# Gather index path reworked: GpSimd gathers unrolled to read SRC and IDX3 in place, index staging on the sync engine dropped

A Trainium2 kernel in raw Bass, reviewed for correctness before it was run.

## The reference

~~~python
import numpy as np
import jax
import jax.numpy as jnp
def _softmax(x, axis=-1):
    return jax.nn.softmax(x, axis=axis)
def _gelu(x):
    return jax.nn.gelu(x, approximate=True)
def _silu(x):
    return jax.nn.silu(x)
def _sigmoid(x):
    return jax.nn.sigmoid(x)
def _layernorm(x, axis=-1, eps=1e-05):
    m = jnp.mean(x, axis=axis, keepdims=True)
    v = jnp.var(x, axis=axis, keepdims=True)
    return (x - m) / jnp.sqrt(v + eps)
def _scatter_add(tgt, idx, src, axis=0):
    return tgt.at[idx].add(src)
def _segment_sum(src, seg, n):
    return jax.ops.segment_sum(src, seg, n)
kernel_name = 'mk_gnn_resnorm_d4_gnn_r8_1d918b'
def setup_inputs(seed: int=0):
    np.random.seed(seed)
    _w = jnp.asarray
    def _rec_inputs():
        import jax
        import jax.numpy as jnp
        _gk = jax.random.key(seed)
        x = -0.000202 + 1 * jax.random.normal(jax.random.fold_in(_gk, 1), (12500, 64), jnp.float32)
        src = jax.random.randint(jax.random.fold_in(_gk, 2), (200000,), 0, 12500, jnp.int32)
        dst = jax.random.randint(jax.random.fold_in(_gk, 3), (200000,), 0, 12500, jnp.int32)
        _o = jnp.argsort(dst, stable=True)
        src = src[_o]
        dst = dst[_o]
        edge_attr_32 = 0.000216709 + 1.00012 * jax.random.normal(jax.random.fold_in(_gk, 12), (200000, 32), jnp.float32)
        edge_type_16 = jax.random.randint(jax.random.fold_in(_gk, 14), (200000,), 0, 16, jnp.int32)
        return (x, src, dst, edge_attr_32, edge_type_16)
    x, src, dst, edge_attr_32, edge_type_16 = _rec_inputs()
    def _L0_gnn_setup():
        import jax, jax.numpy as jnp
        import numpy as np
        N_NODES = 12500
        N_EDGES = 200000
        IN_DIM = 64
        HIDDEN = 256
        OUT_DIM = 64
        key = jax.random.key(seed)
        ks = jax.random.split(key, 6)
        x = jax.random.normal(ks[0], (N_NODES, IN_DIM), dtype=jnp.float32)
        edge_index = jax.random.randint(ks[1], (2, N_EDGES), 0, N_NODES, dtype=jnp.int64)
        W1 = jax.random.normal(ks[2], (IN_DIM, HIDDEN), dtype=jnp.float32) / np.sqrt(IN_DIM)
        b1 = jnp.zeros((HIDDEN,), dtype=jnp.float32)
        W2 = jax.random.normal(ks[3], (HIDDEN, OUT_DIM), dtype=jnp.float32) / np.sqrt(HIDDEN)
        b2 = jnp.zeros((OUT_DIM,), dtype=jnp.float32)
        return {'x': x, 'edge_index': edge_index, 'W1': W1, 'b1': b1, 'W2': W2, 'b2': b2}
    _L0_gnn_all = _L0_gnn_setup()
    _L0_gnn_in = {k: v for k, v in _L0_gnn_all.items() if k in ('W1', 'b1', 'W2', 'b2')}
    del _L0_gnn_all
    def _L1_gnn_setup():
        import jax, jax.numpy as jnp
        import numpy as np
        N_NODES = 6250
        N_EDGES = 100000
        D_NODE = 64
        D_EDGE = 32
        D_HID = 128
        def _mlp(x, W1, b1, W2, b2):
            return jax.nn.relu(x @ W1 + b1) @ W2 + b2
        key = jax.random.key(seed)
        ks = jax.random.split(key, 12)
        inp = {'nodes': jax.random.normal(ks[0], (N_NODES, D_NODE), dtype=jnp.float32), 'row': jax.random.randint(ks[1], (N_EDGES,), 0, N_NODES, dtype=jnp.int32), 'col': jax.random.randint(ks[2], (N_EDGES,), 0, N_NODES, dtype=jnp.int32), 'edge_features': jax.random.normal(ks[3], (N_EDGES, D_EDGE), dtype=jnp.float32)}
        d_in_msg = 2 * D_NODE + D_EDGE
        inp['mW1'] = jax.random.normal(ks[4], (d_in_msg, D_HID), dtype=jnp.float32) / np.sqrt(d_in_msg)
        inp['mb1'] = jnp.zeros((D_HID,), dtype=jnp.float32)
        inp['mW2'] = jax.random.normal(ks[5], (D_HID, D_NODE), dtype=jnp.float32) / np.sqrt(D_HID)
        inp['mb2'] = jnp.zeros((D_NODE,), dtype=jnp.float32)
        d_in_upd = 2 * D_NODE
        inp['uW1'] = jax.random.normal(ks[6], (d_in_upd, D_HID), dtype=jnp.float32) / np.sqrt(d_in_upd)
        inp['ub1'] = jnp.zeros((D_HID,), dtype=jnp.float32)
        inp['uW2'] = jax.random.normal(ks[7], (D_HID, D_NODE), dtype=jnp.float32) / np.sqrt(D_HID)
        inp['ub2'] = jnp.zeros((D_NODE,), dtype=jnp.float32)
        return inp
    _L1_gnn_all = _L1_gnn_setup()
    _L1_gnn_in = {k: v for k, v in _L1_gnn_all.items() if k in ('mW1', 'mb1', 'mW2', 'mb2', 'uW1', 'ub1', 'uW2', 'ub2')}
    del _L1_gnn_all
    def _L2_gnn_setup():
        import jax, jax.numpy as jnp
        import numpy as np
        N, E = (12500, 200000)
        D_IN, D_HID, D_OUT = (64, 128, 64)
        BN_EPS = 1e-05
        L2_EPS = 1e-12
        def _xavier(key, shape):
            fan_in, fan_out = (shape[0], shape[1])
            a = np.sqrt(6.0 / (fan_in + fan_out)).astype(np.float32)
            return jax.random.uniform(key, shape, jnp.float32, -a, a)
        def _l2norm(h):
            n = jnp.sqrt(jnp.sum(h * h, axis=-1, keepdims=True))
            return h / jnp.maximum(n, L2_EPS)
        def _sage_mean(h, src, dst, Wl, Wr, b):
            msg = h[src]
            agg = jax.ops.segment_sum(msg, dst, num_segments=N)
            cnt = jax.ops.segment_sum(jnp.ones((src.shape[0], 1), h.dtype), dst, num_segments=N)
            mean = agg / jnp.maximum(cnt, 1.0)
            out = mean @ Wl + b + h @ Wr
            return _l2norm(out)
        key = jax.random.key(seed)
        ks = jax.random.split(key, 8)
        x = jax.random.normal(ks[0], (N, D_IN), jnp.float32)
        edge_index = jax.random.randint(ks[1], (2, E), 0, N)
        return dict(x=x, edge_index=edge_index, Wl1=_xavier(ks[2], (D_IN, D_HID)), Wr1=_xavier(ks[3], (D_IN, D_HID)), b1=jnp.zeros((D_HID,), jnp.float32), gamma1=jnp.ones((D_HID,), jnp.float32), beta1=jnp.zeros((D_HID,), jnp.float32), Wl2=_xavier(ks[4], (D_HID, D_OUT)), Wr2=_xavier(ks[5], (D_HID, D_OUT)), b2=jnp.zeros((D_OUT,), jnp.float32))
    _L2_gnn_all = _L2_gnn_setup()
    _L2_gnn_in = {k: v for k, v in _L2_gnn_all.items() if k in ('Wl1', 'Wr1', 'b1', 'gamma1', 'beta1', 'Wl2', 'Wr2', 'b2')}
    del _L2_gnn_all
    def _L3_gnn_setup():
        import jax, jax.numpy as jnp
        import numpy as np
        N_NODES = 6250
        N_EDGES = 100000
        D_IN = 64
        D_OUT = 64
        NUM_RELS = 16
        key = jax.random.key(seed)
        k1, k2, k3, k4, k5 = jax.random.split(key, 5)
        feat = jax.random.normal(k1, (N_NODES, D_IN), dtype=jnp.float32)
        weight = jax.random.normal(k2, (NUM_RELS, D_IN, D_OUT), dtype=jnp.float32) * 0.05
        src = jax.random.randint(k3, (N_EDGES,), 0, N_NODES, dtype=jnp.int32)
        dst = jax.random.randint(k4, (N_EDGES,), 0, N_NODES, dtype=jnp.int32)
        etypes = jax.random.randint(k5, (N_EDGES,), 0, NUM_RELS, dtype=jnp.int32)
        return {'feat': feat, 'weight': weight, 'src': src, 'dst': dst, 'etypes': etypes}
    _L3_gnn_all = _L3_gnn_setup()
    _L3_gnn_in = {k: v for k, v in _L3_gnn_all.items() if k in ('weight',)}
    del _L3_gnn_all
    return {'x': x, 'src': src, 'dst': dst, 'edge_attr_32': edge_attr_32, 'edge_type_16': edge_type_16, 'L0_gnn_W1': _L0_gnn_in['W1'], 'L0_gnn_b1': _L0_gnn_in['b1'], 'L0_gnn_W2': _L0_gnn_in['W2'], 'L0_gnn_b2': _L0_gnn_in['b2'], 'L1_gnn_mW1': _L1_gnn_in['mW1'], 'L1_gnn_mb1': _L1_gnn_in['mb1'], 'L1_gnn_mW2': _L1_gnn_in['mW2'], 'L1_gnn_mb2': _L1_gnn_in['mb2'], 'L1_gnn_uW1': _L1_gnn_in['uW1'], 'L1_gnn_ub1': _L1_gnn_in['ub1'], 'L1_gnn_uW2': _L1_gnn_in['uW2'], 'L1_gnn_ub2': _L1_gnn_in['ub2'], 'L2_gnn_Wl1': _L2_gnn_in['Wl1'], 'L2_gnn_Wr1': _L2_gnn_in['Wr1'], 'L2_gnn_b1': _L2_gnn_in['b1'], 'L2_gnn_gamma1': _L2_gnn_in['gamma1'], 'L2_gnn_beta1': _L2_gnn_in['beta1'], 'L2_gnn_Wl2': _L2_gnn_in['Wl2'], 'L2_gnn_Wr2': _L2_gnn_in['Wr2'], 'L2_gnn_b2': _L2_gnn_in['b2'], 'L3_gnn_weight': _L3_gnn_in['weight']}
def reference(x, src, dst, edge_attr_32, edge_type_16, L0_gnn_W1, L0_gnn_b1, L0_gnn_W2, L0_gnn_b2, L1_gnn_mW1, L1_gnn_mb1, L1_gnn_mW2, L1_gnn_mb2, L1_gnn_uW1, L1_gnn_ub1, L1_gnn_uW2, L1_gnn_ub2, L2_gnn_Wl1, L2_gnn_Wr1, L2_gnn_b1, L2_gnn_gamma1, L2_gnn_beta1, L2_gnn_Wl2, L2_gnn_Wr2, L2_gnn_b2, L3_gnn_weight):
    import jax
    import jax.numpy as jnp
    def _L0_gnn_ref(x, edge_index, W1, b1, W2, b2):
        import jax, jax.numpy as jnp
        import numpy as np
        N_NODES = 12500
        N_EDGES = 200000
        IN_DIM = 64
        HIDDEN = 256
        OUT_DIM = 64
        src, dst = (edge_index[0], edge_index[1])
        aggr = jax.ops.segment_sum(x[src], dst, num_segments=N_NODES)
        h = x + aggr
        h = jax.nn.elu(h @ W1 + b1)
        return h @ W2 + b2
    def _L1_gnn_ref(nodes, row, col, edge_features, mW1, mb1, mW2, mb2, uW1, ub1, uW2, ub2):
        import jax, jax.numpy as jnp
        import numpy as np
        N_NODES = 6250
        N_EDGES = 100000
        D_NODE = 64
        D_EDGE = 32
        D_HID = 128
        def _mlp(x, W1, b1, W2, b2):
            return jax.nn.relu(x @ W1 + b1) @ W2 + b2
        msg_in = jnp.concatenate([nodes[row], nodes[col], edge_features], axis=-1)
        messages = _mlp(msg_in, mW1, mb1, mW2, mb2)
        aggregated = jax.ops.segment_sum(messages, col, num_segments=nodes.shape[0])
        upd_in = jnp.concatenate([nodes, aggregated], axis=-1)
        return _mlp(upd_in, uW1, ub1, uW2, ub2)
    def _L2_gnn_ref(x, edge_index, Wl1, Wr1, b1, gamma1, beta1, Wl2, Wr2, b2):
        import jax, jax.numpy as jnp
        import numpy as np
        N, E = (12500, 200000)
        D_IN, D_HID, D_OUT = (64, 128, 64)
        BN_EPS = 1e-05
        L2_EPS = 1e-12
        def _xavier(key, shape):
            fan_in, fan_out = (shape[0], shape[1])
            a = np.sqrt(6.0 / (fan_in + fan_out)).astype(np.float32)
            return jax.random.uniform(key, shape, jnp.float32, -a, a)
        def _l2norm(h):
            n = jnp.sqrt(jnp.sum(h * h, axis=-1, keepdims=True))
            return h / jnp.maximum(n, L2_EPS)
        def _sage_mean(h, src, dst, Wl, Wr, b):
            msg = h[src]
            agg = jax.ops.segment_sum(msg, dst, num_segments=N)
            cnt = jax.ops.segment_sum(jnp.ones((src.shape[0], 1), h.dtype), dst, num_segments=N)
            mean = agg / jnp.maximum(cnt, 1.0)
            out = mean @ Wl + b + h @ Wr
            return _l2norm(out)
        src, dst = (edge_index[0], edge_index[1])
        h = _sage_mean(x, src, dst, Wl1, Wr1, b1)
        mu = jnp.mean(h, axis=0)
        var = jnp.mean((h - mu) ** 2, axis=0)
        h = gamma1 * (h - mu) * jax.lax.rsqrt(var + BN_EPS) + beta1
        h = jax.nn.relu(h)
        out = _sage_mean(h, src, dst, Wl2, Wr2, b2)
        out = out + x
        return _l2norm(out)
    def _L3_gnn_ref(feat, weight, src, dst, etypes):
        import jax, jax.numpy as jnp
        import numpy as np
        N_NODES = 6250
        N_EDGES = 100000
        D_IN = 64
        D_OUT = 64
        NUM_RELS = 16
        num_rels = weight.shape[0]
        h_src = feat[src]
        msg = jnp.zeros((h_src.shape[0], weight.shape[2]), dtype=feat.dtype)
        for r in range(num_rels):
            mask = etypes == r
            msg = msg + h_src * mask[:, None].astype(feat.dtype) @ weight[r]
        out = jax.ops.segment_sum(msg, dst, num_segments=feat.shape[0])
        return out
    edge_index = jnp.stack([src, dst])
    x = _layernorm(x + _L0_gnn_ref(x, edge_index, L0_gnn_W1, L0_gnn_b1, L0_gnn_W2, L0_gnn_b2), axis=-1)
    x = _layernorm(x + _L1_gnn_ref(x, src, dst, edge_attr_32, L1_gnn_mW1, L1_gnn_mb1, L1_gnn_mW2, L1_gnn_mb2, L1_gnn_uW1, L1_gnn_ub1, L1_gnn_uW2, L1_gnn_ub2), axis=-1)
    x = _layernorm(x + _L2_gnn_ref(x, edge_index, L2_gnn_Wl1, L2_gnn_Wr1, L2_gnn_b1, L2_gnn_gamma1, L2_gnn_beta1, L2_gnn_Wl2, L2_gnn_Wr2, L2_gnn_b2), axis=-1)
    x = _layernorm(x + _L3_gnn_ref(x, L3_gnn_weight, src, dst, edge_type_16), axis=-1)
    return x
_drawn_inputs = setup_inputs
def setup_inputs(seed=0):
    import zlib
    import numpy as np
    out = dict(_drawn_inputs(seed))
    spreads = {'L0_gnn_b1': (0.0, 0.362),
     'L0_gnn_b2': (0.0, 0.314),
     'L1_gnn_mb1': (0.0, 0.1),
     'L1_gnn_mb2': (0.0, 0.1),
     'L1_gnn_ub1': (0.0, 0.562),
     'L1_gnn_ub2': (0.0, 0.316),
     'L2_gnn_b1': (0.0, 0.8),
     'L2_gnn_gamma1': (1.0, 0.6),
     'L2_gnn_beta1': (0.0, 0.8),
     'L2_gnn_b2': (0.0, 0.8)}
    factors = {'L2_gnn_Wl1': 8.0, 'L2_gnn_Wr1': 7.363, 'L2_gnn_Wl2': 7.964, 'L2_gnn_Wr2': 5.671}
    for name, (base, spread) in spreads.items():
        noise = np.random.default_rng([zlib.crc32(name.encode()), seed]).standard_normal(out[name].shape)
        drawn = base * np.exp(spread * noise) if base else spread * noise
        out[name] = jnp.asarray(drawn.astype(out[name].dtype))
    for name, factor in factors.items():
        out[name] = (out[name] * factor).astype(out[name].dtype)
    return out
~~~

## The kernel before

This version passed the check below.

Parts that the change does not touch are left out, as marked.

~~~python
from contextlib import ExitStack
import concourse.bass as bass
from concourse import mybir
from concourse.alu_op_type import AluOpType as ALU
F32 = mybir.dt.float32
I32 = mybir.dt.int32
I16 = mybir.dt.int16
ACT = mybir.ActivationFunctionType
AX = mybir.AxisListType
N = 12500
E = 200000
D = 64
H = 128
DE = 32
R = 16
P = 128
GROUP = 8
SUPER = GROUP * P
SLOTS = 4
SUPERS = -(-E // (SUPER * SLOTS)) * SLOTS
TURNS = SUPERS // SLOTS
CHUNKS = SUPERS * GROUP
UNIT = 250
HALF = UNIT // 2
UNITS = N // UNIT
WIN = P - DE
NPAD = N + P + 44
LAYERS = 5
LN_EPS = 1e-5
BN_EPS = 1e-5
NORM_FLOOR_SQ = 1e-24
RMAX = bass.bass_isa.ReduceOp.max
SPANS_READY, ROWS_READY, PREP_READY, TABLES_READY = 5, 31, 33, 35
ROWS_OUT = 4 * 16
CHAIN = [6, 4, 4, 12, 4]
def gnn_kernel(nc, x, xT, src_c, dst_c, dst_r, type_c, efT, W1, b1, W2, b2, mW1, mb1, mW2T, mb2,
               uW1, ub1, uW2, ub2, Wl1, Wr1, sb1, gamma, beta, Wl2, Wr2, sb2, Wrel, out):
    ctx = ExitStack()
    with ctx:
        def sb(name, shape, dt=F32):
            return ctx.enter_context(nc.sbuf_tensor(name, shape, dt))
        def sem(name):
            return ctx.enter_context(nc.semaphore(name))
        def dram(name, shape, dt=F32):
            return nc.dram_tensor(name, shape, dt, kind="Internal").ap()
        near_tab = dram("near_tab", [NPAD, H])
        far_tab = dram("far_tab", [N, H])
        x2_tab = dram("x2_tab", [N, D])
        h_tab = dram("h_tab", [N, H])
        rel_tab = dram("rel_tab", [N * R, D])
        dst_rows = dram("dst_rows", [1, (SUPERS + 2) * SUPER], I16)
        X = sb("X", [P, 2 * UNITS, D + 1])
        AGG = sb("AGG", [P, NPAD])
        HT = sb("HT", [P, N])
        INV = sb("INV", [P, 2 * UNITS])
        SRC = sb("SRC", [P, CHUNKS + SLOTS * GROUP], I32)
        IDX3 = sb("IDX3", [P, CHUNKS + SLOTS * GROUP], I32)
        DREL = sb("DREL", [P, SUPERS + 1, GROUP])
        FIRST = sb("FIRST", [P, SUPERS + 2])
        FIRSTP = sb("FIRSTP", [P, SUPERS + 2])
        FIRST_I = sb("FIRST_I", [1, SUPERS + 2], I32)
        WINS_I = sb("WINS_I", [1, SUPERS + 2], I32)
        DONE_I = sb("DONE_I", [1, TURNS + 1], I32)
        IDXB = sb("IDXB", [P, SLOTS, GROUP], I32)
        G = sb("G", [P, SLOTS, GROUP, P])
        OH = sb("OH", [P, 2, GROUP, WIN])
        DCUR = sb("DCUR", [P, GROUP])
        FCUR = sb("FCUR", [P, 1])
        TICK = sb("TICK", [1, SLOTS])
        MIXT = HT[:, 0:2 * SUPER].rearrange("p (b e) -> p b e", b=2)
        o = 2 * SUPER
        MIXW = HT[:, o:o + 2 * H].rearrange("p (b n) -> p b n", b=2)
        o += 2 * H
        MOREW = HT[0:WIN, o:o + H]
        o += H
        HID = HT[:, o:o + 2 * SUPER].rearrange("p (b e) -> p b e", b=2)
        o += 2 * SUPER
        DROW = HT[0:WIN, o:o + SUPER].bitcast(I16).rearrange("p (b e) -> p b e", b=2)
        o += SUPER
        DI = HT[:, o:o + CHUNKS].bitcast(I32)
        o += CHUNKS
        DF = HT[:, o:o + CHUNKS]
        o += CHUNKS
        T1 = HT[:, o:o + CHUNKS].bitcast(I32)
        o += CHUNKS
        DST16 = HT[:, o:o + CHUNKS // 2].bitcast(I16)
        FA = sb("FA", [1, 2, SUPERS])
        IOTA = sb("IOTA", [P, P])
        PIOTA = sb("PIOTA", [P, 1])
        IDENT = sb("IDENT", [P, P])
        ONES = sb("ONES", [P, HALF])
        ZERO = sb("ZERO", [P, UNIT])
# ... lines 93 to 114 left out
        Z = sb("Z", [P, UNIT])
        XU = sb("XU", [P, 2, D + 1])
        IU = sb("IU", [P, 2])
        XT = sb("XT", [D + 1, UNIT])
        POS = sb("POS", [P, 2 * UNIT])
        NEG = sb("NEG", [P, 2 * UNIT])
        HB = POS[:, 0:UNIT]
        Y = sb("Y", [P, 2, H])
        Y2 = sb("Y2", [P, 2, H])
        XS = sb("XS", [P, 2, D])
        ST6 = sb("ST6", [P, 2, 6])
        MV = sb("MV", [P, 2, 2])
        SS = sb("SS", [P, 2])
        VE = sb("VE", [P, 2])
        SQ = sb("SQ", [P, 2])
        RS = sb("RS", [P, 2])
        STG = sb("STG", [P, 2, R * D])
        GH = STG[:, 0, 0:2 * H].rearrange("p (a c) -> p a c", a=2)
        MM = STG[:, 0, 0:2 * SUPERS]
        MR = STG[:, 1, 0:2 * SUPERS]
        BST = sb("BST", [P, UNITS, 6])
        BMV = sb("BMV", [P, 2])
        BT = sb("BT", [P, 4])
        BSC = sb("BSC", [P, 1])
        BSH = sb("BSH", [P, 1])
        BC = sb("BC", [P, 3])
        CROW = sb("CROW", [P, H])
        GROW = sb("GROW", [P, H])
        def pb(name, shape):
            return ctx.enter_context(nc.psum_tensor(name, shape, F32))
        PH = [pb("PH0", [P, SUPER]), pb("PH1", [P, SUPER])]
        PAG = [pb("PAG0", [P, 512]), pb("PAG1", [P, 512])]
        NA = pb("NA", [P, 512])
        NB = pb("NB", [P, 512])
        PT = NB[:, 256:256 + UNIT]
        x_in = sem("x_in")
        src_in = sem("src_in")
        rows_in = sem("rows_in")
        x_loaded = sem("x_loaded")
        loaded = sem("loaded")
        agg_zero = sem("agg_zero")
        zero_ready = sem("zero_ready")
        const_pool = sem("const_pool")
        prep = sem("prep")
        spans_out = sem("spans_out")
        rows_out = sem("rows_out")
        products = sem("products")
        idx_staged = [sem(f"idx_staged{h}") for h in range(SLOTS)]
        gathered = [sem(f"gathered{h}") for h in range(SLOTS)]
        released = sem("released")
        onehot_ready = sem("onehot_ready")
        summed = sem("summed")
        added = sem("added")
        pool_go, act_go, dve_go = sem("pool_go"), sem("act_go"), sem("dve_go")
        pe_go, sp_go = sem("pe_go"), sem("sp_go")
        far_hot = sem("far_hot")
        far_summed = sem("far_summed")
        far_step = sem("far_step")
        ef_in = [sem("ef_in0"), sem("ef_in1")]
        hotT_ready = sem("hotT_ready")
        pre_done = sem("pre_done")
        mixed = sem("mixed")
        relu_done = sem("relu_done")
        more_in = sem("more_in")
        more_hot = sem("more_hot")
        more_done = sem("more_done")
        staged = [sem(f"staged{p}") for p in range(LAYERS)]
        cleared = [sem(f"cleared{p}") for p in range(LAYERS)]
        chain = [sem(f"chain{p}") for p in range(LAYERS)]
        y_ready = [sem(f"y_ready{p}") for p in range(LAYERS)]
        var_ready = [sem(f"var_ready{p}") for p in range(LAYERS)]
        root_ready = [sem(f"root_ready{p}") for p in range(LAYERS)]
        x_new = [sem(f"x_new{p}") for p in range(LAYERS)]
        x_kept = [sem(f"x_kept{p}") for p in range(LAYERS)]
        flipped = [sem(f"flipped{p}") for p in range(LAYERS)]
        flip_copied = [sem(f"flip_copied{p}") for p in range(LAYERS)]
        stored = [sem(f"stored{p}") for p in range(LAYERS)]
        l0_hidden, l0_pos, l0_neg = sem("l0_hidden"), sem("l0_pos"), sem("l0_neg")
        l0_exp, l0_elu = sem("l0_exp"), sem("l0_elu")
        l0_maps, l0_maps_copied = sem("l0_maps"), sem("l0_maps_copied")
        l1_hidden, l1_relu = sem("l1_hidden"), sem("l1_relu")
        l2_products, l2_scaled, l2_normed = sem("l2_products"), sem("l2_scaled"), sem("l2_normed")
        h_ready = sem("h_ready")
        l2_flipped, l2_kept, l2_stats = sem("l2_flipped"), sem("l2_kept"), sem("l2_stats")
        bn_step, bn_var, bn_root, bn_ready = sem("bn_step"), sem("bn_var"), sem("bn_root"), sem("bn_ready")
        bn_rows = sem("bn_rows")
        bn_shifted, bn_relu = sem("bn_shifted"), sem("bn_relu")
        l3_hot, l3_products, l3_scaled = sem("l3_hot"), sem("l3_products"), sem("l3_scaled")
        l3_map, l3_map_copied = sem("l3_map"), sem("l3_map_copied")
        early = [
            (IDX3[:, 0:CHUNKS], type_c),
            (w1[:, :], W1), (b1c[:, :], b1), (w2[:, :, :], W2.rearrange("(a p) c -> p a c", p=P)),
            (b2r, b2), (ub2r, ub2), (sb2r, sb2), (mb1r[:, H:2 * H], mb1), (sb1r, sb1),
            (wfn[:, 0:H], mW1[0:D, :]), (wfn[:, H:2 * H], mW1[D:2 * D, :]),
            (MIXW[WIN:P, 0, :], mW1[2 * D:2 * D + DE, :]), (MIXW[WIN:P, 1, :], mW1[2 * D:2 * D + DE, :]),
            (mw2T[:, :], mW2T), (mb2c[:, :], mb2), (u1[0:D, :], uW1[0:D, :]), (uw1b[:, :], uW1[D:2 * D, :]),
            (GROW[:, :], gamma.rearrange("h o -> o h").to_broadcast([P, H])),
            (ub1c[:, :], ub1), (uw2[:, :], uW2), (wl1[:, :], Wl1), (wr1[:, :], Wr1), (gam[:, :], gamma),
            (bet[:, :], beta), (wl2[:, :], Wl2), (wr2[:, :], Wr2), (wrel[:, :], Wrel),
        ]
        ALL_LOADED = 16 * (len(early) + 1)
        block = ctx.enter_context(nc.Block())
        def rows_of(tab, u):
            return tab[bass.ds(u * UNIT, UNIT), :].rearrange("(a p) c -> p a c", p=HALF)
        def within(at):
            return nc.s_assert_within(at, 0, N)
        def units_of_turn(eng, i):
            return [eng.value_load(DONE_I[0:1, bass.ds(i + k, 1)], min_val=0, max_val=UNITS) for k in range(2)]
        def stage_of_turn(eng, turn_units, node, h):
            lo, hi = turn_units
            with eng.If(hi > lo):
                node(nc.s_assert_within(lo, 0, UNITS - 1), h)
                if h == SLOTS - 1:
                    second = eng.snap(lo + 1)
                    with eng.If(hi > second):
                        units(eng, second, hi, node)
        def units(eng, lo, hi, node):
            with eng.Fori(lo, hi) as u:
                for h in range(SLOTS):
                    node(nc.s_assert_within(u, 0, UNITS - 1), h)
        def first_left(eng):
            return eng.value_load(DONE_I[0:1, TURNS:TURNS + 1], min_val=0, max_val=UNITS)
        STORE = [32, 16, 16, 32, 16]
        def all_stored(p):
            return STORE[p] * (UNITS + 1)
        def slot_gathered(p, i):
            return i * (16 * GROUP) + 16 * GROUP * (TURNS * p + 1)
        @block.sync
        def _(sp):
            for h in range(SLOTS):
                sp.dma_start(IDXB[:, h, :], src_c[:, h * GROUP:(h + 1) * GROUP]).then_inc(idx_staged[h], 16)
            sp.dma_start(DI, dst_c).then_inc(x_in, 16)
            sp.dma_start(SRC[:, 0:CHUNKS], src_c).then_inc(src_in, 16)
            sp.dma_start(AGG[0:D, 0:N], xT).then_inc(loaded, 16)
            sp.dma_start(T1, dst_r).then_inc(rows_in, 16)
            for tile, array in early:
                sp.dma_start(tile, array).then_inc(loaded, 16)
            sp.wait_ge(zero_ready, 1)
            sp.dma_start(near_tab[N:N + P, :], ZERO[:, 0:H]).then_inc(rows_out, 16)
            sp.dma_start(near_tab[N + P:NPAD, :], ZERO[0:NPAD - N - P, 0:H]).then_inc(rows_out, 16)
            sp.wait_ge(prep, ROWS_READY)
            sp.dma_start(dst_rows[0, 0:SUPERS * SUPER].rearrange("(p c) -> p c", p=P), DST16).then_inc(rows_out, 16)
            sp.dma_start(dst_rows[0, SUPERS * SUPER:].rearrange("(p c) -> p c", p=P),
                         ZERO[:, 0:GROUP].bitcast(I16)).then_inc(rows_out, 16)
            def stream(s, b):
                w0 = sp.value_load(FIRST_I[0:1, bass.ds(s, 1)], min_val=0, max_val=N)
                sp.dma_start(MIXT[WIN:P, b, :], efT[:, bass.ds(s * SUPER, SUPER)]).then_inc(ef_in[b], 16)
                sp.dma_start(DROW[:, b, :], dst_rows[:, bass.ds(s * SUPER, SUPER)].to_broadcast([WIN, SUPER]))\
                  .then_inc(ef_in[b], 16)
                sp.dma_start(MIXW[0:WIN, b, :], near_tab[bass.ds(w0, WIN), :]).then_inc(ef_in[b], 16)
                n = sp.value_load(WINS_I[0:1, bass.ds(s, 1)], min_val=1, max_val=P + 4)
                with sp.If(n > 1):
                    with sp.Fori(1, n) as it:
                        sp.reg_add(more, more, 1)
                        sp.wait_ge(more_done, sp.snap(more))
                        sp.dma_start(MOREW, near_tab[bass.ds(within(w0 + it * WIN), WIN), :])\
                          .then_inc(more_in, 16)
                    sp.wait_ge(more_done, sp.snap(sp.snap(more) + 1))
                    sp.sem_inc(sp_go, 1)
            more = sp.alloc_register("sp_more")
            sp.reg_mov(more, 0)
            sp.wait_ge(const_pool, 2)
            sp.wait_ge(src_in, 16)
            for p in range(LAYERS):
                numbers = IDX3 if p == 4 else SRC
                if p == 4:
                    sp.wait_ge(prep, TABLES_READY)
                for h in range(SLOTS if p else 0):
                    sp.wait_ge(gathered[h], 16 * GROUP * TURNS * p)
                    sp.wait_ge(idx_staged[h], 16 * (TURNS + 1) * p)
                    sp.dma_start(IDXB[:, h, :], numbers[:, h * GROUP:(h + 1) * GROUP]).then_inc(idx_staged[h], 16)
                if p == 1:
                    sp.wait_ge(rows_out, ROWS_OUT)
                    sp.wait_ge(prep, TABLES_READY)
                    sp.wait_ge(stored[0], all_stored(0))
                    stream(0, 0)
                    stream(1, 1)
                with sp.Fori(0, TURNS) as i:
                    for h in range(SLOTS):
                        sp.wait_ge(gathered[h], slot_gathered(p, i))
                        sp.sem_inc(sp_go, 1)
                        sp.dma_start(IDXB[:, h, :], numbers[:, bass.ds(i * (SLOTS * GROUP) + (SLOTS + h) * GROUP, GROUP)])\
                          .then_inc(idx_staged[h], 16)
                        if p == 1:
                            sp.wait_ge(pre_done, i * SLOTS + (h + 2))
                            sp.sem_inc(sp_go, 1)
                            stream(i * SLOTS + (h + 2), h % 2)
            for h in range(SLOTS):
                sp.wait_ge(idx_staged[h], 16 * (TURNS + 1) * LAYERS)
            sp.wait_ge(stored[4], all_stored(4))
        @block.gpsimd
        def _(pool):
            nc.gpsimd.memset(SRC[:, CHUNKS:], 0).then_inc(const_pool, 1)
            nc.gpsimd.memset(IDX3[:, CHUNKS:], 0).then_inc(const_pool, 1)
            nc.gpsimd.iota(IOTA[:, :], [[1, P]], base=0, channel_multiplier=0,
                           allow_small_or_imprecise_dtypes=True).then_inc(const_pool, 1)
            nc.gpsimd.iota(PIOTA[:, :], [[0, 1]], base=0, channel_multiplier=1,
                           allow_small_or_imprecise_dtypes=True).then_inc(const_pool, 1)
            def gathers(p, i, h):
                pool.wait_ge(idx_staged[h], i * 16 + 16 * ((TURNS + 1) * p + 1))
                pool.wait_ge(released, i * SLOTS + (SUPERS * p + h + 1))
                pool.sem_inc(pool_go, 1)
                for j in range(GROUP):
                    pool.indirect_dma_start(
                        out=G[:, h, j, 0:tabs[p].shape[1]], out_offset=None, in_=tabs[p],
                        in_offset=bass.IndirectOffsetOnAxis(ap=IDXB[:, h, j:j + 1], axis=0),
                    ).then_inc(gathered[h], 16)
            tabs = [x, far_tab, x2_tab, h_tab, rel_tab]
            for p in range(LAYERS):
                if p == 1:
                    pool.wait_ge(stored[0], all_stored(0))
                if p == 2:
                    pool.wait_ge(stored[1], all_stored(1))
                if p == 3:
                    pool.wait_ge(stored[2], all_stored(2))
                if p == 4:
                    pool.wait_ge(stored[3], all_stored(3))
                start = 0
                if p == 0:
                    for h in range(SLOTS):
                        gathers(0, 0, h)
                        if h == 0:
                            pool.wait_ge(prep, SPANS_READY)
                            nc.gpsimd.partition_all_reduce(MR, MM, P, RMAX).then_inc(spans_out, 1)
                    start = 1
                with pool.Fori(start, TURNS) as i:
                    for h in range(SLOTS):
                        gathers(p, i, h)
        @block.scalar
        def _(act):
            def root(p, u, n=1, k=0):
                act.wait_ge(var_ready[p], u * n + (k + 1))
                nc.scalar.activation(SQ[0:HALF, :], VE[0:HALF, :], ACT.Sqrt).then_inc(root_ready[p], 1)
            def flip_copy(p, u):
                m = D + 1 if p == 1 else D
                act.wait_ge(flipped[p], u + 1)
                nc.scalar.activation(XT[0:m, :], PT[0:m, :], ACT.Copy).then_inc(flip_copied[p], 1)
            def tile_free(p, u):
                act.wait_ge(stored[p], u * STORE[p] + STORE[p])
                act.sem_inc(act_go, 1)
            def node0(u, stage):
                if stage == 1:
# ... lines 357 to 364 left out
                if stage == 3:
# ... lines 366 to 370 left out
                    act.wait_ge(l0_maps_copied, u + 1)
                    act.dma_start(rows_of(far_tab, u), STG[0:HALF, :, 0:H]).then_inc(stored[0], 16)
                    act.dma_start(rows_of(near_tab, u), STG[0:HALF, :, H:2 * H]).then_inc(stored[0], 16)
            def node1(u, stage):
                if stage == 1:
# ... lines 376 to 380 left out
                if stage == 3:
                    root(1, u)
                    act.wait_ge(x_new[1], u + 1)
                    act.dma_start(rows_of(x2_tab, u), XS[0:HALF, :, :]).then_inc(stored[1], 16)
            def node2(u, stage):
                if stage == 1:
# ... lines 387 to 394 left out
                if stage == 3:
                    act.wait_ge(h_ready, u + 1)
                    act.dma_start(rows_of(h_tab, u), GH[0:HALF, :, :]).then_inc(stored[2], 16)
                    act.wait_ge(l2_flipped, u + 1)
                    act.sem_inc(act_go, 1)
                    nc.scalar.activation(HT[:, bass.ds(u * UNIT, UNIT)], NA[:, 0:UNIT], ACT.Copy).then_inc(l2_kept, 1)
            def node3(u, stage):
                if stage == 0:
# ... lines 403 to 414 left out
                if stage == 3:
                    flip_copy(3, u)
                    tile_free(3, u)
                    for a in range(2):
# ... lines 419 to 424 left out
                        act.dma_start(rel_tab[bass.ds(u * (UNIT * R) + a * (HALF * R), HALF * R), :]
                                      .rearrange("(p r) d -> p (r d)", r=R), STG[0:HALF, a, :]).then_inc(stored[3], 16)
            def node4(u, stage):
                if stage == 2:
                    root(4, u)
                if stage == 3:
                    act.wait_ge(x_new[4], u + 1)
                    act.dma_start(rows_of(out, u), XS[0:HALF, :, :]).then_inc(stored[4], 16)
            def batch_norm_root():
                act.wait_ge(bn_var, 1)
                nc.scalar.activation(BT[:, 1:2], BT[:, 0:1], ACT.Sqrt).then_inc(bn_root, 1)
            node = [node0, node1, node2, node3, node4]
            for p in range(LAYERS):
                act.sem_inc(stored[p], STORE[p])
            act.wait_ge(zero_ready, 1)
            nc.scalar.copy(AGG[D:P, 0:N].rearrange("p (u n) -> p u n", n=UNIT),
# ... lines 441 to 443 left out
            act.dma_start(X[0:HALF, :, 0:D], x.rearrange("(a p) c -> p a c", p=HALF)).then_inc(x_loaded, 16)
            act.wait_ge(prep, TABLES_READY)
            act.sem_inc(act_go, 1)
            for p in range(LAYERS):
                if p == 2:
                    act.wait_ge(ef_in[1], 48 * (SUPERS // 2 + 1))
                if p == 3:
                    act.wait_ge(bn_ready, 1)
                    act.wait_ge(stored[2], all_stored(2))
                with act.Fori(0, TURNS) as i:
                    turn_units = units_of_turn(act, i)
                    for h in range(SLOTS):
# ... lines 456 to 467 left out
        def _(dve):
            step = [0]
            def link(ins):
                step[0] += 1
                ins.then_inc(prep, 1)
                dve.wait_ge(prep, step[0])
            nc.vector.memset(ONES[:, :], 1.0)
            nc.vector.memset(rows[:, 3 * D:3 * D + H], 0.0)
            nc.vector.memset(G[:, :, :, D:D + 1], 1.0).then_inc(released, SLOTS)
            nc.vector.memset(ZERO[:, :], 0.0).then_inc(zero_ready, 1)
            dve.wait_ge(x_in, 16)
            link(nc.vector.tensor_copy(DF, DI))
            DFv = DF.rearrange("p (s j) -> p s j", j=GROUP)
            link(nc.vector.tensor_reduce(MM[:, 0:SUPERS], DFv, AX.X, ALU.max))
            link(nc.vector.tensor_reduce(MR[:, 0:SUPERS], DFv, AX.X, ALU.min))
            link(nc.vector.tensor_scalar_mul(MM[:, SUPERS:], MR[:, 0:SUPERS], -1.0))
            link(nc.vector.memset(FIRST[:, SUPERS:], 0.0))
            assert step[0] == SPANS_READY
            dve.wait_ge(const_pool, 4)
            link(nc.vector.tensor_scalar(IDENT[:, :], IOTA[:, :], PIOTA[:, 0:1], None, ALU.is_equal))
            dve.wait_ge(spans_out, 1)
            link(nc.vector.memset(WINS_I[:, SUPERS:], 1))
            link(nc.vector.tensor_scalar_mul(FIRST[:, 0:SUPERS], MR[:, SUPERS:], -1.0))
            link(nc.vector.tensor_scalar(FIRSTP[:, :], FIRST[:, :], PIOTA[:, 0:1], None, ALU.add))
            link(nc.vector.tensor_copy(FIRST_I[:, :], FIRST[0:1, :]))
            link(nc.vector.tensor_tensor(DREL[:, 0:SUPERS, :], DFv,
                                         FIRST[:, 0:SUPERS].unsqueeze(2).to_broadcast([P, SUPERS, GROUP]),
                                         ALU.subtract))
            link(nc.vector.tensor_copy(DREL[:, SUPERS, :], DREL[:, 0, :]))
            assert WIN == 3 * 32 and N // 32 < 512
            link(nc.vector.tensor_tensor(FA[:, 0, 0:SUPERS], MR[0:1, 0:SUPERS], FIRST[0:1, 0:SUPERS], ALU.subtract))
            wins = WINS_I[:, 0:SUPERS]
            link(nc.vector.tensor_copy(wins, FA[:, 0, 0:SUPERS]))
            link(nc.vector.tensor_single_scalar(wins, wins, 5, ALU.logical_shift_right))
            link(nc.vector.tensor_scalar(wins, wins, 171.0, None, ALU.mult))
            link(nc.vector.tensor_single_scalar(wins, wins, 9, ALU.logical_shift_right))
            link(nc.vector.tensor_scalar(wins, wins, 1.0, None, ALU.add))
            link(nc.vector.memset(FA[:, :, :], float(N)))
            link(nc.vector.tensor_reduce(FA[:, 0, 0:TURNS], FIRST[0:1, 0:SUPERS].rearrange("p (i h) -> p i h", h=SLOTS),
                                         AX.X, ALU.min))
            a = 0
            for k in (1, 2, 4, 8, 16, 32):
                link(nc.vector.tensor_tensor(FA[:, 1 - a, 0:TURNS], FA[:, a, 0:TURNS], FA[:, a, k:k + TURNS], ALU.min))
                a = 1 - a
            link(nc.vector.tensor_scalar(FA[:, 1 - a, 0:TURNS], FA[:, a, 0:TURNS], -(UNIT - 1) / 2, 1.0 / UNIT,
                                         ALU.add, ALU.mult))
            link(nc.vector.tensor_scalar_max(FA[:, a, 0:TURNS], FA[:, 1 - a, 0:TURNS], 0.0))
            link(nc.vector.tensor_copy(DONE_I[:, 1:], FA[:, a, 0:TURNS]))
            link(nc.vector.memset(DONE_I[:, 0:2], 0))
            dve.wait_ge(rows_in, 16)
# ... lines 518 to 520 left out
            link(nc.vector.tensor_copy(mu[:, :], NA[:, 0:H]))
            link(nc.vector.tensor_copy(u1[D:D + 1, :], NB[0:1, 0:H]))
            dve.wait_ge(agg_zero, 2)
            dve.sem_inc(mixed, 1)
            dve.sem_inc(added, 2)
            assert step[0] == PREP_READY, step[0]
            def one_hot(b, d):
                return nc.vector.tensor_tensor(OH[:, b, :, :], IOTA[:, 0:WIN].unsqueeze(1).to_broadcast([P, GROUP, WIN]),
                                               d.unsqueeze(2).to_broadcast([P, GROUP, WIN]), ALU.is_equal)
            def targets(s):
                return DREL[:, bass.ds(s, 1), :].rearrange("p a j -> p (a j)")
            one_hot(0, targets(0)).then_inc(onehot_ready, 1)
            dve.wait_ge(src_in, 16)
            dve.wait_ge(loaded, ALL_LOADED)
            link(nc.vector.tensor_scalar(DI, SRC[:, 0:CHUNKS], float(R), None, ALU.mult))
            link(nc.vector.tensor_tensor(IDX3[:, 0:CHUNKS], IDX3[:, 0:CHUNKS], DI, ALU.add))
            assert step[0] == TABLES_READY, step[0]
            far = dve.alloc_register("dve_far")
            steps = dve.alloc_register("dve_steps")
            more = dve.alloc_register("dve_more")
            for reg in (far, steps, more):
                dve.reg_mov(reg, 0)
            def far_link(ins):
                ins.then_inc(far_step, 1)
                dve.reg_add(steps, steps, 1)
                dve.wait_ge(far_step, dve.snap(steps))
                dve.sem_inc(dve_go, 1)
            def add_window(b, m, at):
                dst = AGG[0:m, bass.ds(at, WIN)]
                return nc.vector.tensor_tensor(dst, dst, PAG[b][0:m, 0:WIN], ALU.add)
            def add_super(p, s, h, m):
                b = h % 2
                w0 = dve.value_load(FIRST_I[0:1, bass.ds(s, 1)], min_val=0, max_val=N)
                n = dve.value_load(WINS_I[0:1, bass.ds(s, 1)], min_val=1, max_val=P + 4)
                dve.wait_ge(summed, s + (SUPERS * p + 1))
                dve.wait_ge(added, s + (SUPERS * p + 2))
                add_window(b, m, w0).then_inc(added, 1)
                with dve.If(n > 1):
                    dve.wait_ge(added, s + (SUPERS * p + 3))
                    far_link(nc.vector.tensor_scalar(DCUR[:, :], targets(s), 0.0, None, ALU.add))
                    with dve.Fori(1, n) as it:
                        far_link(nc.vector.tensor_scalar(DCUR[:, :], DCUR[:, :], -float(WIN), None, ALU.add))
                        one_hot(b, DCUR[:, :]).then_inc(far_hot, 1)
                        dve.reg_add(far, far, 1)
# ... lines 565 to 568 left out
            def release(h):
                nc.vector.memset(TICK[:, h:h + 1], 0.0).then_inc(released, 1)
            def hot_T(t, b, uses, first=False):
                dve.wait_ge(ef_in[b], uses * 48)
                if not first:
                    dve.wait_ge(pre_done, t)
                dve.sem_inc(dve_go, 1)
                nc.vector.tensor_scalar(MIXT[0:WIN, b, :], DROW[:, b, :], FIRSTP[0:WIN, bass.ds(t, 1)], None,
                                        ALU.is_equal).then_inc(hotT_ready, 1)
            def more_hot_T(t, b):
                n = dve.value_load(WINS_I[0:1, bass.ds(t, 1)], min_val=1, max_val=P + 4)
                with dve.If(n > 1):
                    dve.wait_ge(pre_done, t + 2)
                    far_link(nc.vector.tensor_scalar(FCUR[:, :], FIRSTP[:, bass.ds(t, 1)], 0.0, None, ALU.add))
                    with dve.Fori(1, n) as it:
                        dve.reg_add(more, more, 1)
                        dve.wait_ge(more_done, dve.snap(more))
# ... lines 586 to 611 left out
            def layer_norm(p, u, run, n=1, k=0):
# ... lines 613 to 615 left out
                run(nc.vector.bn_aggr(MV[0:HALF, 0, :], ST6[0:HALF, 0, :]),
                    nc.vector.bn_aggr(MV[0:HALF, 1, :], ST6[0:HALF, 1, :]))
                nc.vector.tensor_scalar(VE[0:HALF, :], MV[0:HALF, :, 1], LN_EPS, None, ALU.add).then_inc(var_ready[p], 1)
                dve.wait_ge(root_ready[p], u * n + (k + 1))
                run(nc.vector.reciprocal(RS[0:HALF, :], SQ[0:HALF, :]))
                if p in (1, 4):
                    dve.wait_ge(stored[p], u * STORE[p] + STORE[p])
                for a_ in range(2):
                    last = nc.vector.tensor_scalar(XS[0:HALF, a_, :], Y[0:HALF, a_, 0:D], MV[0:HALF, a_, 0:1],
                                                   RS[0:HALF, a_:a_ + 1], ALU.subtract, ALU.mult)
                last.then_inc(x_new[p], 1)
                if p < 4:
                    dve.wait_ge(x_new[p], u + 1)
                    move(X[0:HALF, bass.ds(u * 2, 2), 0:D], XS[0:HALF, :, :]).then_inc(x_kept[p], 1)
            def inverse_norm(p, u, run, w, n, k):
                y = Y[0:HALF, :, 0:w]
# ... lines 632 to 677 left out
            def node2(u, stage):
                if stage == 0:
                    fetch(2, u, D)
                if stage == 2:
# ... lines 682 to 690 left out
                    dve.wait_ge(l2_normed, u + 1)
                    dve.wait_ge(stored[2], u * STORE[2] + STORE[2])
                    nc.vector.tensor_tensor(GH[0:HALF, :, :], Y2[0:HALF, :, :],
                                            GROW[0:HALF, :].unsqueeze(1).to_broadcast([HALF, 2, H]), ALU.mult)\
# ... lines 695 to 701 left out
            def batch_norm():
                dve.wait_ge(l2_stats, UNITS)
                nc.vector.bn_aggr(BMV[:, :], BST[:, :, :].rearrange("p u c -> p (u c)")).then_inc(bn_step, 1)
                dve.wait_ge(bn_step, 1)
                nc.vector.tensor_scalar(BT[:, 0:1], BMV[:, 1:2], BN_EPS, None, ALU.add).then_inc(bn_var, 1)
                dve.wait_ge(bn_root, 1)
                nc.vector.reciprocal(BT[:, 2:3], BT[:, 1:2]).then_inc(bn_step, 1)
                dve.wait_ge(bn_step, 2)
                nc.vector.tensor_tensor(BSC[:, :], BT[:, 2:3], gam[:, :], ALU.mult).then_inc(bn_step, 1)
                dve.wait_ge(bn_step, 3)
                nc.vector.tensor_tensor(BT[:, 3:4], BMV[:, 0:1], BSC[:, :], ALU.mult).then_inc(bn_step, 1)
                nc.vector.tensor_tensor(BC[:, 0:1], BMV[:, 0:1], gam[:, :], ALU.mult).then_inc(bn_step, 1)
                nc.vector.tensor_tensor(BC[:, 1:2], BT[:, 1:2], bet[:, :], ALU.mult).then_inc(bn_step, 1)
                dve.wait_ge(bn_step, 6)
                nc.vector.tensor_tensor(BC[:, 2:3], BC[:, 1:2], BC[:, 0:1], ALU.subtract).then_inc(bn_step, 1)
                nc.vector.tensor_scalar(wl2[:, :], wl2[:, :], BT[:, 2:3], None, ALU.mult).then_inc(bn_step, 1)
                nc.vector.tensor_tensor(BSH[:, :], bet[:, :], BT[:, 3:4], ALU.subtract).then_inc(bn_ready, 1)
                dve.wait_ge(bn_rows, 1)
                move(CROW[:, :], NA[:, 0:H]).then_inc(bn_step, 1)
                dve.wait_ge(bn_step, 9)
            def shift(p, i, h):
                rows_ = G[:, h, :, :]
                dve.wait_ge(gathered[h], slot_gathered(p, i))
                nc.vector.tensor_tensor(rows_, rows_, CROW[:, :].unsqueeze(1).to_broadcast([P, GROUP, H]), ALU.add)\
                  .then_inc(bn_shifted, 1)
# ... lines 727 to 756 left out
            for p in range(LAYERS):
# ... lines 758 to 766 left out
                with dve.Fori(0, TURNS) as i:
                    turn_units = units_of_turn(dve, i)
                    for h in range(SLOTS):
                        if p == 1:
                            hot_T(i * SLOTS + (h + 1), (h + 1) % 2, i * (SLOTS // 2) + ((h + 1) // 2 + 1))
                            dve.wait_ge(pre_done, i * SLOTS + (h + 2))
                            dve.wait_ge(gathered[h], slot_gathered(p, i))
                            nc.vector.tensor_tensor(HID[:, h % 2, :], PH[h % 2][:, :],
                                                    G[:, h, :, :].rearrange("p j c -> p (j c)"), ALU.add)\
# ... lines 776 to 798 left out
        def _(pe):
# ... lines 800 to 810 left out
            mm(NB[0:1, 0:H], mb2c[:, :], uw1b[:, :]).then_inc(products, 1)
            pe.wait_ge(prep, PREP_READY)
            pe.sem_inc(pe_go, 1)
            far = pe.alloc_register("pe_far")
# ... lines 815 to 822 left out
            def sum_super(p, i, h, n, m):
# ... lines 824 to 829 left out
                else:
                    pe.wait_ge(gathered[h], i * (16 * GROUP) + 16 * GROUP * (TURNS * p + 1))
                sum_window(p, h, m).then_inc(summed, 1)
                with pe.If(n > 1):
# ... lines 834 to 837 left out
            def pre(t, b, uses, first=False):
# ... lines 839 to 844 left out
                for j in range(GROUP):
                    c = slice(j * P, (j + 1) * P)
                    last = mm(PH[b][:, c], MIXT[:, b, c], MIXW[:, b, :], j % 4 == 0, j % 4 == 3)
                last.then_inc(pre_done, 1)
                with pe.If(n > 1):
                    with pe.Fori(1, n) as it:
# ... lines 851 to 956 left out
def kernel(x, src, dst, edge_attr_32, edge_type_16, L0_gnn_W1, L0_gnn_b1, L0_gnn_W2, L0_gnn_b2,
# ... lines 958 to 987 left out
    args = [nc.dram_tensor(f"in_{name}", a.shape, mybir.dt.from_np(a.dtype), kind="ExternalInput").ap()
            for name, a in arrays.items()]
    out = nc.dram_tensor("out", (N, D), F32, kind="ExternalOutput").ap()
# ... lines 991 to 994 left out
~~~

## The change

The gathers used to read their row numbers from a small buffer, IDXB, which the sync engine refilled by DMA for every super in every layer, because the GpSimd loop needed a fixed index operand. The change unrolls the GpSimd loop over all supers of all layers, so each indirect DMA names its own column of SRC or IDX3. The staging DMAs, their semaphores and the padding columns go away, and the sync engine is left with the layer-1 edge stream. The first 32 columns of SRC load under their own semaphore, so the first four supers can start early.

~~~diff
--- before.py
+++ after.py
@@ -16,8 +16,9 @@
 P = 128
 GROUP = 8
 SUPER = GROUP * P
 SLOTS = 4
+AHEAD = SLOTS * GROUP
 SUPERS = -(-E // (SUPER * SLOTS)) * SLOTS
 TURNS = SUPERS // SLOTS
 CHUNKS = SUPERS * GROUP
 UNIT = 250
@@ -52,17 +53,16 @@
         X = sb("X", [P, 2 * UNITS, D + 1])
         AGG = sb("AGG", [P, NPAD])
         HT = sb("HT", [P, N])
         INV = sb("INV", [P, 2 * UNITS])
-        SRC = sb("SRC", [P, CHUNKS + SLOTS * GROUP], I32)
-        IDX3 = sb("IDX3", [P, CHUNKS + SLOTS * GROUP], I32)
+        SRC = sb("SRC", [P, CHUNKS], I32)
+        IDX3 = sb("IDX3", [P, CHUNKS], I32)
         DREL = sb("DREL", [P, SUPERS + 1, GROUP])
         FIRST = sb("FIRST", [P, SUPERS + 2])
         FIRSTP = sb("FIRSTP", [P, SUPERS + 2])
         FIRST_I = sb("FIRST_I", [1, SUPERS + 2], I32)
         WINS_I = sb("WINS_I", [1, SUPERS + 2], I32)
         DONE_I = sb("DONE_I", [1, TURNS + 1], I32)
-        IDXB = sb("IDXB", [P, SLOTS, GROUP], I32)
         G = sb("G", [P, SLOTS, GROUP, P])
         OH = sb("OH", [P, 2, GROUP, WIN])
         DCUR = sb("DCUR", [P, GROUP])
         FCUR = sb("FCUR", [P, 1])
@@ -158,15 +158,15 @@
         prep = sem("prep")
         spans_out = sem("spans_out")
         rows_out = sem("rows_out")
         products = sem("products")
-        idx_staged = [sem(f"idx_staged{h}") for h in range(SLOTS)]
+        first_in = sem("first_in")
         gathered = [sem(f"gathered{h}") for h in range(SLOTS)]
         released = sem("released")
         onehot_ready = sem("onehot_ready")
         summed = sem("summed")
         added = sem("added")
-        pool_go, act_go, dve_go = sem("pool_go"), sem("act_go"), sem("dve_go")
+        act_go, dve_go = sem("act_go"), sem("dve_go")
         pe_go, sp_go = sem("pe_go"), sem("sp_go")
         far_hot = sem("far_hot")
         far_summed = sem("far_summed")
         far_step = sem("far_step")
@@ -201,9 +201,9 @@
         bn_shifted, bn_relu = sem("bn_shifted"), sem("bn_relu")
         l3_hot, l3_products, l3_scaled = sem("l3_hot"), sem("l3_products"), sem("l3_scaled")
         l3_map, l3_map_copied = sem("l3_map"), sem("l3_map_copied")
         early = [
-            (IDX3[:, 0:CHUNKS], type_c),
+            (IDX3[:, :], type_c),
             (w1[:, :], W1), (b1c[:, :], b1), (w2[:, :, :], W2.rearrange("(a p) c -> p a c", p=P)),
             (b2r, b2), (ub2r, ub2), (sb2r, sb2), (mb1r[:, H:2 * H], mb1), (sb1r, sb1),
             (wfn[:, 0:H], mW1[0:D, :]), (wfn[:, H:2 * H], mW1[D:2 * D, :]),
             (MIXW[WIN:P, 0, :], mW1[2 * D:2 * D + DE, :]), (MIXW[WIN:P, 1, :], mW1[2 * D:2 * D + DE, :]),
@@ -240,12 +240,11 @@
         def slot_gathered(p, i):
             return i * (16 * GROUP) + 16 * GROUP * (TURNS * p + 1)
         @block.sync
         def _(sp):
-            for h in range(SLOTS):
-                sp.dma_start(IDXB[:, h, :], src_c[:, h * GROUP:(h + 1) * GROUP]).then_inc(idx_staged[h], 16)
+            sp.dma_start(SRC[:, 0:AHEAD], src_c[:, 0:AHEAD]).then_inc(first_in, 16)
             sp.dma_start(DI, dst_c).then_inc(x_in, 16)
-            sp.dma_start(SRC[:, 0:CHUNKS], src_c).then_inc(src_in, 16)
+            sp.dma_start(SRC[:, AHEAD:], src_c[:, AHEAD:]).then_inc(src_in, 16)
             sp.dma_start(AGG[0:D, 0:N], xT).then_inc(loaded, 16)
             sp.dma_start(T1, dst_r).then_inc(rows_in, 16)
             for tile, array in early:
                 sp.dma_start(tile, array).then_inc(loaded, 16)
@@ -272,75 +271,54 @@
                     sp.wait_ge(more_done, sp.snap(sp.snap(more) + 1))
                     sp.sem_inc(sp_go, 1)
             more = sp.alloc_register("sp_more")
             sp.reg_mov(more, 0)
-            sp.wait_ge(const_pool, 2)
-            sp.wait_ge(src_in, 16)
-            for p in range(LAYERS):
-                numbers = IDX3 if p == 4 else SRC
-                if p == 4:
-                    sp.wait_ge(prep, TABLES_READY)
-                for h in range(SLOTS if p else 0):
-                    sp.wait_ge(gathered[h], 16 * GROUP * TURNS * p)
-                    sp.wait_ge(idx_staged[h], 16 * (TURNS + 1) * p)
-                    sp.dma_start(IDXB[:, h, :], numbers[:, h * GROUP:(h + 1) * GROUP]).then_inc(idx_staged[h], 16)
-                if p == 1:
-                    sp.wait_ge(rows_out, ROWS_OUT)
-                    sp.wait_ge(prep, TABLES_READY)
-                    sp.wait_ge(stored[0], all_stored(0))
-                    stream(0, 0)
-                    stream(1, 1)
-                with sp.Fori(0, TURNS) as i:
-                    for h in range(SLOTS):
-                        sp.wait_ge(gathered[h], slot_gathered(p, i))
-                        sp.sem_inc(sp_go, 1)
-                        sp.dma_start(IDXB[:, h, :], numbers[:, bass.ds(i * (SLOTS * GROUP) + (SLOTS + h) * GROUP, GROUP)])\
-                          .then_inc(idx_staged[h], 16)
-                        if p == 1:
-                            sp.wait_ge(pre_done, i * SLOTS + (h + 2))
-                            sp.sem_inc(sp_go, 1)
-                            stream(i * SLOTS + (h + 2), h % 2)
-            for h in range(SLOTS):
-                sp.wait_ge(idx_staged[h], 16 * (TURNS + 1) * LAYERS)
+            sp.wait_ge(rows_out, ROWS_OUT)
+            sp.wait_ge(prep, TABLES_READY)
+            sp.wait_ge(stored[0], all_stored(0))
+            stream(0, 0)
+            stream(1, 1)
+            with sp.Fori(0, TURNS) as i:
+                for h in range(SLOTS):
+                    sp.wait_ge(pre_done, i * SLOTS + (h + 2))
+                    sp.sem_inc(sp_go, 1)
+                    stream(i * SLOTS + (h + 2), h % 2)
             sp.wait_ge(stored[4], all_stored(4))
         @block.gpsimd
         def _(pool):
-            nc.gpsimd.memset(SRC[:, CHUNKS:], 0).then_inc(const_pool, 1)
-            nc.gpsimd.memset(IDX3[:, CHUNKS:], 0).then_inc(const_pool, 1)
             nc.gpsimd.iota(IOTA[:, :], [[1, P]], base=0, channel_multiplier=0,
                            allow_small_or_imprecise_dtypes=True).then_inc(const_pool, 1)
             nc.gpsimd.iota(PIOTA[:, :], [[0, 1]], base=0, channel_multiplier=1,
                            allow_small_or_imprecise_dtypes=True).then_inc(const_pool, 1)
-            def gathers(p, i, h):
-                pool.wait_ge(idx_staged[h], i * 16 + 16 * ((TURNS + 1) * p + 1))
-                pool.wait_ge(released, i * SLOTS + (SUPERS * p + h + 1))
-                pool.sem_inc(pool_go, 1)
+            tabs = [x, far_tab, x2_tab, h_tab, rel_tab]
+            def gathers(p, s):
+                numbers = IDX3 if p == 4 else SRC
+                h = s % SLOTS
+                pool.wait_ge(released, SUPERS * p + s + 1)
                 for j in range(GROUP):
+                    c = s * GROUP + j
                     pool.indirect_dma_start(
                         out=G[:, h, j, 0:tabs[p].shape[1]], out_offset=None, in_=tabs[p],
-                        in_offset=bass.IndirectOffsetOnAxis(ap=IDXB[:, h, j:j + 1], axis=0),
+                        in_offset=bass.IndirectOffsetOnAxis(ap=numbers[:, c:c + 1], axis=0),
                     ).then_inc(gathered[h], 16)
-            tabs = [x, far_tab, x2_tab, h_tab, rel_tab]
+            pool.wait_ge(first_in, 16)
             for p in range(LAYERS):
                 if p == 1:
                     pool.wait_ge(stored[0], all_stored(0))
                 if p == 2:
                     pool.wait_ge(stored[1], all_stored(1))
                 if p == 3:
                     pool.wait_ge(stored[2], all_stored(2))
                 if p == 4:
+                    pool.wait_ge(prep, TABLES_READY)
                     pool.wait_ge(stored[3], all_stored(3))
-                start = 0
-                if p == 0:
-                    for h in range(SLOTS):
-                        gathers(0, 0, h)
-                        if h == 0:
-                            pool.wait_ge(prep, SPANS_READY)
-                            nc.gpsimd.partition_all_reduce(MR, MM, P, RMAX).then_inc(spans_out, 1)
-                    start = 1
-                with pool.Fori(start, TURNS) as i:
-                    for h in range(SLOTS):
-                        gathers(p, i, h)
+                for s in range(SUPERS):
+                    gathers(p, s)
+                    if p == 0 and s == 0:
+                        pool.wait_ge(prep, SPANS_READY)
+                        nc.gpsimd.partition_all_reduce(MR, MM, P, RMAX).then_inc(spans_out, 1)
+                    if p == 0 and s == SLOTS - 1:
+                        pool.wait_ge(src_in, 16)
         @block.scalar
         def _(act):
             def root(p, u, n=1, k=0):
                 act.wait_ge(var_ready[p], u * n + (k + 1))
@@ -482,9 +460,9 @@
             link(nc.vector.tensor_reduce(MR[:, 0:SUPERS], DFv, AX.X, ALU.min))
             link(nc.vector.tensor_scalar_mul(MM[:, SUPERS:], MR[:, 0:SUPERS], -1.0))
             link(nc.vector.memset(FIRST[:, SUPERS:], 0.0))
             assert step[0] == SPANS_READY
-            dve.wait_ge(const_pool, 4)
+            dve.wait_ge(const_pool, 2)
             link(nc.vector.tensor_scalar(IDENT[:, :], IOTA[:, :], PIOTA[:, 0:1], None, ALU.is_equal))
             dve.wait_ge(spans_out, 1)
             link(nc.vector.memset(WINS_I[:, SUPERS:], 1))
             link(nc.vector.tensor_scalar_mul(FIRST[:, 0:SUPERS], MR[:, SUPERS:], -1.0))
@@ -529,12 +507,13 @@
                                                d.unsqueeze(2).to_broadcast([P, GROUP, WIN]), ALU.is_equal)
             def targets(s):
                 return DREL[:, bass.ds(s, 1), :].rearrange("p a j -> p (a j)")
             one_hot(0, targets(0)).then_inc(onehot_ready, 1)
+            dve.wait_ge(first_in, 16)
             dve.wait_ge(src_in, 16)
             dve.wait_ge(loaded, ALL_LOADED)
-            link(nc.vector.tensor_scalar(DI, SRC[:, 0:CHUNKS], float(R), None, ALU.mult))
-            link(nc.vector.tensor_tensor(IDX3[:, 0:CHUNKS], IDX3[:, 0:CHUNKS], DI, ALU.add))
+            link(nc.vector.tensor_scalar(DI, SRC[:, :], float(R), None, ALU.mult))
+            link(nc.vector.tensor_tensor(IDX3[:, :], IDX3[:, :], DI, ALU.add))
             assert step[0] == TABLES_READY, step[0]
             far = dve.alloc_register("dve_far")
             steps = dve.alloc_register("dve_steps")
             more = dve.alloc_register("dve_more")
~~~

## The check

The check is the build for the chip, then a run in the instruction-level simulator with its race detector on. The run must end, and the outputs must be finite and agree with the reference within bounds. The ways it can end:

A. it passes
B. a data race: two accesses to the same memory (SBUF, PSUM or DRAM) that nothing orders, a PSUM bank conflict among them
C. a semaphore race: a wait that different increments can meet, or an increment or clear that is not ordered with a wait and can change what the wait sees
D. deadlock or hang: instructions wait on each other for ever, whether the build finds the cycle, the simulator stops, or the run times out
E. NaN or inf turns up in an output or on the way
F. wrong values: finite, but they differ from the reference by more than the check allows
G. a read of memory that was never written or still holds another tile's data, or an access out of bounds
H. the build refuses the kernel: no space, an operand or instruction that the hardware rules do not allow, or a check of the builder such as low-precision accumulation
I. the chip stops the program with an error

## The review, before the run

Sizes: SUPERS = 196, TURNS = 49, CHUNKS = 1568, AHEAD = 32.

**Index data before use.** `SRC[:, 0:AHEAD]` signals `first_in`, and GpSimd waits for 16 before any gather. Supers 0 to 3 read columns 0 to 31. After `s == SLOTS - 1` GpSimd waits for `src_in`, so super 4 (column 32 on) is covered. The last column is 195·8+7 = 1567, in range, so the removed padding is never read. The two SRC loads write disjoint columns. In layer 4 the gathers read IDX3 after `pool.wait_ge(prep, TABLES_READY)`, which follows the last DVE write to it. The DVE reads all of SRC and now waits for `first_in` as well as `src_in`. Nothing rewrites either array later.

**Reuse of G.** This deserves the least trust, because one of two gates is gone. Previously the staging also waited for `gathered[h]`. What remains is `pool.wait_ge(released, SUPERS * p + s + 1)`. The opening memset adds 4, so super 4 needs 5, which is the release of super 0 in the same slot. At layer 1, super 0 needs 197, which is 193 releases, so super 192 (slot 0) is free. The formula equals the old `i * SLOTS + (SUPERS * p + h + 1)`.

A release must also imply that the earlier gather landed, or two gathers of one slot could overlap. In the summing path PE waits for `gathered[h]` and increments `summed`, and the DVE waits for that. In layer 1 the DVE waits for `gathered[h]` before the HID add, and in layer 3 `shift` waits for it. The release calls themselves are in omitted lines. However, reads of G were already protected only by `released`, and that part is untouched.

**`gathered[h]` counts.** Eight DMAs of 16 per super give 128, and `slot_gathered` asks for 128·(49p+i+1). Increments of the next turn start only after release, so each threshold needs every DMA of its turn. The maximum is 31360, as before.

**Tables.** Each layer still waits for `stored[p-1]` in full before its first gather. Those waits also imply that the previous layer's gathers were consumed.

**Sync stream.** It now depends on `pre_done`, not on `gathered`. `stream(t+2)` overwrites MIXT, DROW and MIXW of parity t%2. `pre_done >= t+2` matches the threshold the DVE uses before it reads PH for super t, so it stands for completion of `pre(t)`. The DVE's first read of DROW precedes that through `hotT_ready`. Later windows are held by the `more_done` wait at the end of the earlier `stream(t)`. None of these buffers lies in G, and the waits above already order the refills, so the lost wait is not needed here. Entry still waits for `rows_out` (64), TABLES_READY and `stored[0]`.

**Other counts.** `const_pool` loses two memset increments and the DVE wait falls from 4 to 2, still both iotas. `loaded` has the same number of DMAs. A stale wait for 4 in an omitted line would hang, but the only visible waits on it were the DVE's and the deleted one on sync.

**Deadlock.** First loads are unconditional on sync. Super 0 needs only the G memset and `first_in`, then the all-reduce needs SPANS_READY, which depends on `x_in` alone. Sync no longer couples gather progress to the stream, so the wait graph shrinks.

**End of run.** Sync still waits for all of `stored[4]`; no staging DMA remains to drain.

**Build.** GpSimd now carries 7840 static indirect DMAs and 980 `released` waits. Each index operand is a [128, 1] int32 column, 4-byte aligned, so it meets the start-alignment rule on the Trainium skill's SBUF page. At most four supers (32 DMAs) are in flight, as before. SBUF use falls. The larger program is the remaining build risk. Dropping `pool.sem_inc(pool_go, 1)` is harmless: no visible wait reads `pool_go`, and other code here issues consecutive waits directly before work.

**Numerics.** Same indices, same tables, same order of summation.

Chances: A 90%, B 3%, C 1%, D 2%, E 0.5%, F 1%, G 0.5%, H 1.5%, I 0.5%.

Forecast: A.

## The result

The version passed the check. It also gave the right result on a Trainium2 chip.

## Why

The version passed the build and the simulator with its race detector, and it gave the right result on a Trainium2 chip. No earlier try and no run with a part left out is shown. The orderings below come from the code, and every slip is "not run".

**First index columns.** The opening DVE memset does `.then_inc(released, SLOTS)`, so supers 0 to 3, which wait for `released` 1 to 4, can pass without any consumer. They read columns 0 to 31 of SRC. What orders them after the load is `pool.wait_ge(first_in, 16)`. The split works because `AHEAD = SLOTS * GROUP` covers exactly the supers that the four opening credits let through. With AHEAD at 8, super 1 would read column 8 with neither `src_in` nor a real release behind it (not run).

**The other columns.** Super 4 starts at column 32, and GpSimd waits for `src_in` after super 3. A second path gives the same order. Super 4 needs `released` at 5, so, going by the increments that are printed, at least one call of `release`. That function is defined after `dve.wait_ge(src_in, 16)`, so every call of it is issued after that wait. The explicit wait is safe and direct, but it is not the only order.

Two other added waits are backed up in the same way:
- The DVE's `first_in` wait follows `dve.wait_ge(spans_out, 1)`. GpSimd issues that all-reduce after its own `first_in` wait.
- GpSimd's `pool.wait_ge(prep, TABLES_READY)` in layer 4 is backed by `stored[3]`. The scalar engine issues those stores after its own TABLES_READY wait.

**Reuse of G.** `pool.wait_ge(released, SUPERS * p + s + 1)` is the old count with `s` for `i * SLOTS + h`. Super 4 needs 5, which is four credits plus the release of super 0 in the same slot. The last wait, in layer 4, is 784+195+1 = 980, against 984 if each super is released once in each layer. Without the `+ 1`, super 4 would pass on the opening credits alone and could overwrite slot 0 before its consumer had finished (not run).

The old staging waited for `gathered[h]` before refilling IDXB. That wait is not needed for IDXB now, since the indices stay in place. The landing of the earlier gather in a slot must therefore follow from its release. The consumers' waits that are printed, such as `dve.wait_ge(gathered[h], slot_gathered(p, i))` in the layer-1 HID add, support this. The release calls are in lines left out, so the clean detector run has to close that step.

**`gathered[h]` counts.** Each super adds 8·16 = 128 to its slot's semaphore, and the readers wait for `128·(49p+i+1)`. Increments of the next trip need a release first, so a threshold cannot be met by a mixture of trips.

**`const_pool`.** Two memsets went, leaving two iotas, and the DVE wait fell from 4 to 2. Left at 4, it would never be met, and the DVE would stop before building IDENT (not run).

**Sync stream.** The buffers it refills (MIXT, DROW, MIXW, and MOREW where a super has later windows) are not in G. The retained `sp.wait_ge(pre_done, i * SLOTS + (h + 2))` guards the refill, together with the `more_done` waits in `stream` where a super has later windows; the removed `gathered` wait guarded IDXB. Any starting value of `pre_done` is in lines left out, but the threshold did not change.

**Not settled.** The result does not show whether the change is faster. It does not show which of the doubled waits could be dropped, nor whether `pool_go` had ever been needed. It shows only that the build, the detector and the chip run accept the code without it.

## On a chip

The chip run gave the right result, but it samples one set of DMA timings. The Trainium skill's page "DMA: Bandwidth & Descriptors" says that DMAs are not ordered by sharing an engine or queue and that only the full increment of 16 means the data has landed, so the order here rests on the waits in the code rather than on that one run. Nothing shown measures how the chip fetches and issues the 7,840 unrolled gathers.

## The review in hindsight

The forecast was right. The deciding steps were the counts: "The last column is 195·8+7 = 1567, in range", "super 4 needs 5, which is the release of super 0 in the same slot", and the fall of `const_pool` to two increments against a wait for 2.

It also put its least trust in the correct place, the removal of the `gathered` gate before a slot is refilled. It said which consumers' waits stand in for that gate and that the release calls were not printed.

One analysis could have gone further. The review takes the `src_in`, `first_in` and TABLES_READY waits at face value. The printed code shows a second path for each: `release` is defined below the DVE's `src_in` wait, `spans_out` comes from a GpSimd instruction behind `first_in`, and the `stored[3]` stores come after the scalar engine's TABLES_READY wait. Of the added waits, only GpSimd's opening `first_in` wait has no such backup in the printed code, and that for super 0. Finding that would have shown which of the added waits carried the most weight.

## What to carry to other kernels

When a staging buffer is removed, list everything its semaphore ordered, directly and through other engines, and find the remaining wait that gives each of those orders. Where the opening credits let work start early, check that the part of the input loaded under the early semaphore covers all of that work, and that the work after it is ordered after the load of the rest. After increments are deleted, recount each wait on that semaphore with real numbers, here two iotas against a wait for 2.
